# Full decoder layer in raw Bass: phazor-scan attention stack, FFT autocorrelation by form matrices, MXFP4 feed-forward, run as a four-stage pipeline over 16 row pairs

A Trainium2 kernel in raw Bass, reviewed for correctness before it was run.

## The reference

~~~python
import numpy as np
import jax
import jax.numpy as jnp
def _softmax(x, axis=-1):
    return jax.nn.softmax(x, axis=axis)
def _gelu(x):
    return jax.nn.gelu(x, approximate=True)
def _silu(x):
    return jax.nn.silu(x)
def _sigmoid(x):
    return jax.nn.sigmoid(x)
def _layernorm(x, axis=-1, eps=1e-05):
    m = jnp.mean(x, axis=axis, keepdims=True)
    v = jnp.var(x, axis=axis, keepdims=True)
    return (x - m) / jnp.sqrt(v + eps)
def _scatter_add(tgt, idx, src, axis=0):
    return tgt.at[idx].add(src)
def _segment_sum(src, seg, n):
    return jax.ops.segment_sum(src, seg, n)
kernel_name = 'mk_decoder_postln_d1_seqx_r8_bb5d4b'
def setup_inputs(seed: int=0):
    np.random.seed(seed)
    _w = jnp.asarray
    def _rec_inputs():
        import jax
        import jax.numpy as jnp
        _rk = jax.random.key(seed)
        x = -0.000125 + 0.9999 * jax.random.normal(jax.random.fold_in(_rk, 1), (32, 64, 512), jnp.float32)
        _lenS = 64 - jax.random.randint(jax.random.fold_in(_rk, 7), (32,), 0, max(1, 64 // 4) + 1, jnp.int32)
        _lenS2 = 64 - jax.random.randint(jax.random.fold_in(_rk, 8), (32,), 0, max(1, 64 // 4) + 1, jnp.int32)
        _ctx_4096P = jax.random.normal(jax.random.fold_in(_rk, 11), (32, 16, 512), jnp.float32)
        _ctx_4096c = jax.random.dirichlet(jax.random.fold_in(_rk, 511), 0.3 * jnp.ones((16,), jnp.float32), (32, 64))
        _ctx_4096t = jnp.einsum('bsk,bkd->bsd', _ctx_4096c, _ctx_4096P)
        _ctx_4096t = _ctx_4096t * jax.lax.rsqrt(jnp.mean(jnp.square(_ctx_4096t)) + 1e-12) * 0.953939
        ctx_4096 = -1.52775e-05 + 0.999936 * (_ctx_4096t + 0.3 * jax.random.normal(jax.random.fold_in(_rk, 611), (32, 64, 512), jnp.float32))
        return (x, ctx_4096)
    x, ctx_4096 = _rec_inputs()
    def _L0_attn_setup():
        import jax, jax.numpy as jnp
        import numpy as np
        DEPTH, DIM, DFF, VOCAB = (4, 64, 256, 512)
        EPS = 1e-05
        def layernorm(x, w, b):
            mu = jnp.mean(x, axis=-1, keepdims=True)
            var = jnp.mean((x - mu) ** 2, axis=-1, keepdims=True)
            return (x - mu) * jax.lax.rsqrt(var + EPS) * w + b
        def sconv(x, phazor_c, last_conv_c):
            B, L, D = x.shape
            r = jnp.abs(phazor_c)
            p = jnp.tanh(r) * jnp.exp(1j * jnp.angle(phazor_c))
            prog = p[None, :] ** jnp.arange(L, dtype=jnp.float32)[:, None]
            filt_fft = jnp.fft.fft(prog, n=2 * L, axis=0)
            x_fft = jnp.fft.fft(x.astype(jnp.complex64), n=2 * L, axis=1)
            conv = jnp.fft.ifft(filt_fft[None] * x_fft, axis=1)[:, :L]
            conv = conv + last_conv_c[None, None, :] * prog[None] * p[None, None, :]
            return conv.real.astype(x.dtype)
        def _forward(x, Win, bin, ln1_w, ln1_b, phz_re, phz_im, lc_re, lc_im, sc_lin, ln2_w, ln2_b, W1, b1, W2, b2, lnl_w, lnl_b, Wout, bout):
            h = jnp.einsum('blv,dv->bld', x, Win) + bin
            def body(h, p):
                l1w, l1b, pr, pi, lr, li, scl, l2w, l2b, w1, b1_, w2, b2_ = p
                y = jax.nn.silu(layernorm(h, l1w, l1b))
                y = sconv(y, pr + 1j * pi, lr + 1j * li)
                h = h + y * scl
                y = layernorm(h, l2w, l2b)
                y = jax.nn.silu(jnp.einsum('bld,fd->blf', y, w1) + b1_)
                y = jnp.einsum('blf,df->bld', y, w2) + b2_
                return (h + y, None)
            xs = (ln1_w, ln1_b, phz_re, phz_im, lc_re, lc_im, sc_lin, ln2_w, ln2_b, W1, b1, W2, b2)
            h, _ = jax.lax.scan(body, h, xs)
            h = layernorm(h, lnl_w, lnl_b)
            return jnp.einsum('bld,vd->blv', h, Wout) + bout
        key = jax.random.key(seed)
        ks = jax.random.split(key, 20)
        f32 = jnp.float32
        inp = {}
        inp['x'] = jax.random.normal(ks[0], (2, 512, VOCAB), dtype=f32)
        inp['Win'] = jax.random.normal(ks[1], (DIM, VOCAB), dtype=f32) * VOCAB ** (-0.5)
        inp['bin'] = jnp.zeros((DIM,), f32)
        inp['ln1_w'] = jnp.ones((DEPTH, DIM), f32)
        inp['ln1_b'] = jnp.zeros((DEPTH, DIM), f32)
        ang = 2 * np.pi * jnp.arange(DIM, dtype=f32) / DIM
        mag = jnp.abs(jax.random.normal(ks[2], (DEPTH, DIM), dtype=f32))
        inp['phz_re'] = mag * jnp.cos(ang)[None]
        inp['phz_im'] = mag * jnp.sin(ang)[None]
        inp['lc_re'] = jax.random.normal(ks[3], (DEPTH, DIM), dtype=f32)
        inp['lc_im'] = jax.random.normal(ks[4], (DEPTH, DIM), dtype=f32)
        inp['sc_lin'] = jnp.ones((DEPTH, DIM), f32)
        inp['ln2_w'] = jnp.ones((DEPTH, DIM), f32)
        inp['ln2_b'] = jnp.zeros((DEPTH, DIM), f32)
        inp['W1'] = jax.random.normal(ks[5], (DEPTH, DFF, DIM), dtype=f32) * DIM ** (-0.5)
        inp['b1'] = jnp.zeros((DEPTH, DFF), f32)
        inp['W2'] = jax.random.normal(ks[6], (DEPTH, DIM, DFF), dtype=f32) * DFF ** (-0.5)
        inp['b2'] = jnp.zeros((DEPTH, DIM), f32)
        inp['lnl_w'] = jnp.ones((DIM,), f32)
        inp['lnl_b'] = jnp.zeros((DIM,), f32)
        inp['Wout'] = jax.random.normal(ks[7], (VOCAB, DIM), dtype=f32) * DIM ** (-0.5)
        inp['bout'] = jnp.zeros((VOCAB,), f32)
        return inp
    _L0_attn_all = _L0_attn_setup()
    _L0_attn_in = {k: v for k, v in _L0_attn_all.items() if k in ('Win', 'bin', 'ln1_w', 'ln1_b', 'phz_re', 'phz_im', 'lc_re', 'lc_im', 'sc_lin', 'ln2_w', 'ln2_b', 'W1', 'b1', 'W2', 'b2', 'lnl_w', 'lnl_b', 'Wout', 'bout')}
    del _L0_attn_all
    def _L0_xattn_setup():
        import jax, jax.numpy as jnp
        import numpy as np
        H = 8
        C = 2
        def _autocorrelation(Q, K, V):
            B, L, D = Q.shape
            d = D // H
            q = Q.reshape(B, L, H, d).transpose(0, 2, 1, 3)
            k = K.reshape(B, L, H, d).transpose(0, 2, 1, 3)
            v = V.reshape(B, L, H, d).transpose(0, 2, 1, 3)
            qf = jnp.fft.fft(q, axis=2)
            kf = jnp.fft.fft(k, axis=2)
            corr = jnp.fft.ifft(qf * jnp.conj(kf), axis=2).real
            topk = int(C * np.log(L))
            w, idx = jax.lax.top_k(corr.transpose(0, 1, 3, 2), topk)
            w = jax.nn.softmax(w, axis=-1)
            pos = jnp.arange(L)[:, None]
            out = jnp.zeros_like(v)
            for i in range(topk):
                g = jnp.minimum(idx[:, :, None, :, i] + pos, L - 1)
                out = out + w[:, :, None, :, i] * jnp.take_along_axis(v, g, axis=2)
            return out.transpose(0, 2, 1, 3).reshape(B, L, D)
        key = jax.random.key(seed)
        k1, k2, k3 = jax.random.split(key, 3)
        B, L, D = (16, 64, 512)
        Q = jax.random.normal(k1, (B, L, D), dtype=jnp.float32)
        K = jax.random.normal(k2, (B, L, D), dtype=jnp.float32)
        V = jax.random.normal(k3, (B, L, D), dtype=jnp.float32)
        return {'Q': Q, 'K': K, 'V': V}
    _L0_xattn_all = _L0_xattn_setup()
    _L0_xattn_in = {k: v for k, v in _L0_xattn_all.items() if k in ()}
    del _L0_xattn_all
    def _L0_ffn_setup():
        import jax, jax.numpy as jnp
        import numpy as np
        BLOCK_SIZE = 32
        E2M1_MAX = 6.0
        E2M1_EMAX = 2.0
        def quantize_mxfp4(t):
            shp = t.shape
            tb = t.reshape(shp[:-1] + (shp[-1] // BLOCK_SIZE, BLOCK_SIZE))
            amax = jnp.max(jnp.abs(tb), axis=-1, keepdims=True)
            safe_amax = jnp.where(amax > 0, amax, 1.0)
            shared_exp = jnp.floor(jnp.log2(safe_amax)) - E2M1_EMAX
            scale = jnp.exp2(shared_exp)
            v = tb / scale
            av = jnp.abs(v)
            e = jnp.clip(jnp.floor(jnp.log2(jnp.maximum(av, 2.0 ** (-10)))), 0.0, E2M1_EMAX)
            step = jnp.exp2(e - 1.0)
            q = jnp.clip(jnp.round(av / step) * step, 0.0, E2M1_MAX) * jnp.sign(v)
            return (q * scale).reshape(shp)
        key = jax.random.key(seed)
        kx, kw, kb = jax.random.split(key, 3)
        B, S, K, N = (2, 512, 512, 512)
        x = jax.random.normal(kx, (B, S, K), dtype=jnp.float32)
        weight = jax.random.normal(kw, (N, K), dtype=jnp.float32) * 0.02
        bias = jax.random.normal(kb, (N,), dtype=jnp.float32) * 0.02
        return {'x': x, 'weight': weight, 'bias': bias}
    _L0_ffn_all = _L0_ffn_setup()
    _L0_ffn_in = {k: v for k, v in _L0_ffn_all.items() if k in ('weight', 'bias')}
    del _L0_ffn_all
    return {'x': x, 'ctx_4096': ctx_4096, 'L0_attn_Win': _L0_attn_in['Win'], 'L0_attn_bin': _L0_attn_in['bin'], 'L0_attn_ln1_w': _L0_attn_in['ln1_w'], 'L0_attn_ln1_b': _L0_attn_in['ln1_b'], 'L0_attn_phz_re': _L0_attn_in['phz_re'], 'L0_attn_phz_im': _L0_attn_in['phz_im'], 'L0_attn_lc_re': _L0_attn_in['lc_re'], 'L0_attn_lc_im': _L0_attn_in['lc_im'], 'L0_attn_sc_lin': _L0_attn_in['sc_lin'], 'L0_attn_ln2_w': _L0_attn_in['ln2_w'], 'L0_attn_ln2_b': _L0_attn_in['ln2_b'], 'L0_attn_W1': _L0_attn_in['W1'], 'L0_attn_b1': _L0_attn_in['b1'], 'L0_attn_W2': _L0_attn_in['W2'], 'L0_attn_b2': _L0_attn_in['b2'], 'L0_attn_lnl_w': _L0_attn_in['lnl_w'], 'L0_attn_lnl_b': _L0_attn_in['lnl_b'], 'L0_attn_Wout': _L0_attn_in['Wout'], 'L0_attn_bout': _L0_attn_in['bout'], 'L0_ffn_weight': _L0_ffn_in['weight'], 'L0_ffn_bias': _L0_ffn_in['bias']}
def reference(x, ctx_4096, L0_attn_Win, L0_attn_bin, L0_attn_ln1_w, L0_attn_ln1_b, L0_attn_phz_re, L0_attn_phz_im, L0_attn_lc_re, L0_attn_lc_im, L0_attn_sc_lin, L0_attn_ln2_w, L0_attn_ln2_b, L0_attn_W1, L0_attn_b1, L0_attn_W2, L0_attn_b2, L0_attn_lnl_w, L0_attn_lnl_b, L0_attn_Wout, L0_attn_bout, L0_ffn_weight, L0_ffn_bias):
    import jax
    import jax.numpy as jnp
    def _L0_attn_ref(x, Win, bin, ln1_w, ln1_b, phz_re, phz_im, lc_re, lc_im, sc_lin, ln2_w, ln2_b, W1, b1, W2, b2, lnl_w, lnl_b, Wout, bout):
        import jax, jax.numpy as jnp
        import numpy as np
        DEPTH, DIM, DFF, VOCAB = (4, 64, 256, 512)
        EPS = 1e-05
        def layernorm(x, w, b):
            mu = jnp.mean(x, axis=-1, keepdims=True)
            var = jnp.mean((x - mu) ** 2, axis=-1, keepdims=True)
            return (x - mu) * jax.lax.rsqrt(var + EPS) * w + b
        def sconv(x, phazor_c, last_conv_c):
            B, L, D = x.shape
            r = jnp.abs(phazor_c)
            p = jnp.tanh(r) * jnp.exp(1j * jnp.angle(phazor_c))
            prog = p[None, :] ** jnp.arange(L, dtype=jnp.float32)[:, None]
            filt_fft = jnp.fft.fft(prog, n=2 * L, axis=0)
            x_fft = jnp.fft.fft(x.astype(jnp.complex64), n=2 * L, axis=1)
            conv = jnp.fft.ifft(filt_fft[None] * x_fft, axis=1)[:, :L]
            conv = conv + last_conv_c[None, None, :] * prog[None] * p[None, None, :]
            return conv.real.astype(x.dtype)
        def _forward(x, Win, bin, ln1_w, ln1_b, phz_re, phz_im, lc_re, lc_im, sc_lin, ln2_w, ln2_b, W1, b1, W2, b2, lnl_w, lnl_b, Wout, bout):
            h = jnp.einsum('blv,dv->bld', x, Win) + bin
            def body(h, p):
                l1w, l1b, pr, pi, lr, li, scl, l2w, l2b, w1, b1_, w2, b2_ = p
                y = jax.nn.silu(layernorm(h, l1w, l1b))
                y = sconv(y, pr + 1j * pi, lr + 1j * li)
                h = h + y * scl
                y = layernorm(h, l2w, l2b)
                y = jax.nn.silu(jnp.einsum('bld,fd->blf', y, w1) + b1_)
                y = jnp.einsum('blf,df->bld', y, w2) + b2_
                return (h + y, None)
            xs = (ln1_w, ln1_b, phz_re, phz_im, lc_re, lc_im, sc_lin, ln2_w, ln2_b, W1, b1, W2, b2)
            h, _ = jax.lax.scan(body, h, xs)
            h = layernorm(h, lnl_w, lnl_b)
            return jnp.einsum('bld,vd->blv', h, Wout) + bout
        return _forward(x, Win, bin, ln1_w, ln1_b, phz_re, phz_im, lc_re, lc_im, sc_lin, ln2_w, ln2_b, W1, b1, W2, b2, lnl_w, lnl_b, Wout, bout)
    def _L0_xattn_ref(Q, K, V):
        import jax, jax.numpy as jnp
        import numpy as np
        H = 8
        C = 2
        def _autocorrelation(Q, K, V):
            B, L, D = Q.shape
            d = D // H
            q = Q.reshape(B, L, H, d).transpose(0, 2, 1, 3)
            k = K.reshape(B, L, H, d).transpose(0, 2, 1, 3)
            v = V.reshape(B, L, H, d).transpose(0, 2, 1, 3)
            qf = jnp.fft.fft(q, axis=2)
            kf = jnp.fft.fft(k, axis=2)
            corr = jnp.fft.ifft(qf * jnp.conj(kf), axis=2).real
            topk = int(C * np.log(L))
            w, idx = jax.lax.top_k(corr.transpose(0, 1, 3, 2), topk)
            w = jax.nn.softmax(w, axis=-1)
            pos = jnp.arange(L)[:, None]
            out = jnp.zeros_like(v)
            for i in range(topk):
                g = jnp.minimum(idx[:, :, None, :, i] + pos, L - 1)
                out = out + w[:, :, None, :, i] * jnp.take_along_axis(v, g, axis=2)
            return out.transpose(0, 2, 1, 3).reshape(B, L, D)
        return _autocorrelation(Q, K, V)
    def _L0_ffn_ref(x, weight, bias):
        import jax, jax.numpy as jnp
        import numpy as np
        BLOCK_SIZE = 32
        E2M1_MAX = 6.0
        E2M1_EMAX = 2.0
        def quantize_mxfp4(t):
            shp = t.shape
            tb = t.reshape(shp[:-1] + (shp[-1] // BLOCK_SIZE, BLOCK_SIZE))
            amax = jnp.max(jnp.abs(tb), axis=-1, keepdims=True)
            safe_amax = jnp.where(amax > 0, amax, 1.0)
            shared_exp = jnp.floor(jnp.log2(safe_amax)) - E2M1_EMAX
            scale = jnp.exp2(shared_exp)
            v = tb / scale
            av = jnp.abs(v)
            e = jnp.clip(jnp.floor(jnp.log2(jnp.maximum(av, 2.0 ** (-10)))), 0.0, E2M1_EMAX)
            step = jnp.exp2(e - 1.0)
            q = jnp.clip(jnp.round(av / step) * step, 0.0, E2M1_MAX) * jnp.sign(v)
            return (q * scale).reshape(shp)
        xq = quantize_mxfp4(x)
        wq = quantize_mxfp4(weight)
        out = jnp.einsum('bsk,nk->bsn', xq, wq) + bias
        return out
    x = _layernorm(x + _L0_attn_ref(x, L0_attn_Win, L0_attn_bin, L0_attn_ln1_w, L0_attn_ln1_b, L0_attn_phz_re, L0_attn_phz_im, L0_attn_lc_re, L0_attn_lc_im, L0_attn_sc_lin, L0_attn_ln2_w, L0_attn_ln2_b, L0_attn_W1, L0_attn_b1, L0_attn_W2, L0_attn_b2, L0_attn_lnl_w, L0_attn_lnl_b, L0_attn_Wout, L0_attn_bout), axis=-1)
    x = _layernorm(x + _L0_xattn_ref(x, ctx_4096, ctx_4096), axis=-1)
    x = _layernorm(x + _L0_ffn_ref(x, L0_ffn_weight, L0_ffn_bias), axis=-1)
    return x
_drawn_inputs = setup_inputs
def setup_inputs(seed=0):
    import zlib
    import numpy as np
    out = dict(_drawn_inputs(seed))
    spreads = {'L0_attn_bin': (0.0, 0.1),
     'L0_attn_ln1_w': (1.0, 0.2),
     'L0_attn_ln1_b': (0.0, 0.1),
     'L0_attn_sc_lin': (1.0, 0.2),
     'L0_attn_ln2_w': (1.0, 0.2),
     'L0_attn_ln2_b': (0.0, 0.1),
     'L0_attn_b1': (0.0, 0.1),
     'L0_attn_b2': (0.0, 0.1),
     'L0_attn_lnl_w': (1.0, 0.2),
     'L0_attn_lnl_b': (0.0, 0.1),
     'L0_attn_bout': (0.0, 0.1)}
    factors = {'L0_ffn_bias': 3.121}
    for name, (base, spread) in spreads.items():
        noise = np.random.default_rng([zlib.crc32(name.encode()), seed]).standard_normal(out[name].shape)
        drawn = base * np.exp(spread * noise) if base else spread * noise
        out[name] = jnp.asarray(drawn.astype(out[name].dtype))
    for name, factor in factors.items():
        out[name] = (out[name] * factor).astype(out[name].dtype)
    return out
~~~

## The kernel

A first version; none has passed the check yet.

The kernel keeps the whole layer on chip. Four phazor/MLP blocks run on a channel-major `H`, while TensorE and ScalarE also transform the context into real "forms" held in `ctxf`. A software pipeline over 16 pairs of sequences (LAG 3) then does the output projection, the top-8 autocorrelation by three-multiply real DFT matrices, and the MXFP4 matmul, each followed by a residual and a layernorm. The clamped gather becomes half a cyclic plus half a negacyclic correlation with the last sample subtracted. All ordering is by hand-counted semaphores, with `Chain` and `StepChain` tracking the same-engine waits.

~~~python
from contextlib import ExitStack
import concourse.bass as bass
import numpy as np
from concourse import mybir
ALU = mybir.AluOpType
ACT = mybir.ActivationFunctionType
AX_X = mybir.AxisListType.X
F32 = mybir.dt.float32
BF16 = mybir.dt.bfloat16
I32 = mybir.dt.int32
P = 128
NB = 32
L = 64
V = 512
D = 64
F = 256
DEPTH = 4
EPS = 1e-5
ROWS = NB * L
PAIRS = ROWS // P
HC = ROWS // 2
SEQ = HC // L
N = 512
VC = V // P
BLK = 32
NBLK = V // BLK
TOP = 8
NG = VC * 2
LAG = 3
MAGIC = 1.5 * 2.0 ** 22
SELECTED = -3.0e38
PICKED = -2.9e38
(CY_A, CY_B, CY_N, XQ_B, XW_A, XW_B, XW_N, IC_A, IC_B, OI_A, OI_B, OI_N, IDENT, CENTER, MEAN) = range(15)
NMAT = 15
def correlation_matrices():
    t = np.arange(L, dtype=np.float64)
    def forms(w):
        yr, yi = np.cos(np.outer(w, t)), -np.sin(np.outer(w, t))
        y = np.stack([yr, yr + yi, yi - yr], 1).reshape(-1, L)
        x = np.stack([yr + yi, yr, yi], 1).reshape(-1, L)
        c, s = 2 / L * np.cos(np.outer(w, t)), 2 / L * np.sin(np.outer(w, t))
        corr = np.stack([c - s, s, c], 1).reshape(-1, L)
        back = np.stack([c + s, -s, c], 1).reshape(-1, L)
        return y, x, corr, back
    one, alt, zero = np.ones((1, L)), (-1.0) ** t[None], np.zeros((1, L))
    last = np.eye(L)[L - 1:]
    y, x, corr, back = forms(2 * np.pi * np.arange(1, 32) / L)
    cy = np.concatenate([y, one, alt, last])
    xq = np.concatenate([x, one, alt, zero])
    xw = np.concatenate([x, one, alt, one])
    ic = np.concatenate([corr, one / L, alt / L, zero])
    oc = np.concatenate([back, one / L, alt / L, one]) / 2
    ny, nx, _, nback = forms(2 * np.pi * (np.arange(32) + 0.5) / L)
    ny = ny.copy()
    ny[:, L - 1] -= ny.sum(1)
    on = nback / 2
    def into(a, b):
        m = np.zeros((P, P))
        m[:L, :L], m[L:, L:] = a.T, b.T
        return m
    def rest(c, n):
        m = np.zeros((P, P))
        for s in range(2):
            m[s * L:(s + 1) * L, s * 32:(s + 1) * 32] = c.T
            m[s * L:(s + 1) * L, 64 + s * 32:96 + s * 32] = n.T
        return m
    zr = np.zeros((32, L))
    mats = [into(cy[:64], cy[:64]), rest(cy[64:], ny[64:]), into(ny[:64], ny[:64]), rest(xq[64:], zr),
            into(xw[:64], xw[:64]), rest(xw[64:], nx[64:]), into(nx[:64], nx[:64]),
            into(ic[:64], ic[:64]).T, rest(ic[64:], zr).T,
            into(oc[:64], oc[:64]).T, rest(oc[64:], on[64:]).T, into(on[:64], on[:64]).T,
            np.eye(P),
            np.kron(np.eye(2), np.eye(D) - 1.0 / D), np.kron(np.eye(2), np.full((D, D), 1.0 / D))]
    return np.concatenate(mats, 1).astype(np.float32)
(LN1_W, LN1_B, LN2_W, LN2_B, B2, B1_0, B1_1, PHZ_RE, PHZ_IM, LC_RE, LC_IM, SCL) = range(12)
NVEC = 12
BIN, LNL_W, LNL_B = (NVEC * DEPTH + k for k in range(3))
NCOLS = NVEC * DEPTH + 3
T_COS, T_SIN, T_COSG, T_SING, T_R, T_INIT = (k * L for k in range(6))
T_VEC = T_INIT + 2
T_LEN = T_VEC + 7
CTX_RING = 4
CTX_PER_LAYER = PAIRS // DEPTH
class Chain:
    def __init__(self, eng, sem, base=0):
        self.eng, self.sem, self.base, self.n = eng, sem, base, 0
    def __call__(self, ins):
        ins.then_inc(self.sem, 1)
        self.n += 1
        return self.base + self.n
    def wait(self, mark):
        self.eng.wait_ge(self.sem, mark)
    def then_wait(self, ins):
        self.wait(self(ins))
class StepChain(Chain):
    def __init__(self, eng, sem, start, full):
        super().__init__(eng, sem, start)
        self.start, self.full, self.last = start, full, None
    def begin(self, at, n):
        if self.last == "peeled" or self.last is None:
            self.start += self.n
        if at is None:
            assert self.last != "loop" or self.n == self.full, self.n
            self.base = self.start + self.full * (n - LAG)
            self.last = "loop"
        else:
            if self.last == "loop":
                assert self.n == self.full, self.n
                self.start += self.full * (PAIRS - 1 - LAG)
            self.base, self.last = self.start, "peeled"
        self.n = 0
def build(nc, xT, x, ctx_in, consts_in, winT, w1T, w2T, woutT, cols, wq_in, rows, out):
    with ExitStack() as stack:
        def sb(name, shape, dt=F32):
            return stack.enter_context(nc.sbuf_tensor(name, shape, dt))
        def sem(name):
            return stack.enter_context(nc.semaphore(name))
        ps = stack.enter_context(nc.psum_tensor("ps", [P, 8 * N], F32))
        def bank(b, n=1):
            return ps[:, b * N:(b + n) * N]
        ctxf = sb("ctxf", [P, PAIRS * 3 * N])
        X = sb("X", [P, PAIRS * N])
        big = sb("big", [P, 8192])
        H = sb("H", [P, HC])
        consts = sb("consts", [P, NMAT * P])
        ident_bf = sb("ident_bf", [P, P], BF16)
        ctx_ring = sb("ctx_ring", [P, CTX_RING * N])
        win_sb = sb("win_sb", [P, VC * D])
        w1z = sb("w1z", [P, 2 * F])
        w2_sb = sb("w2_sb", [P, 2 * D])
        woz = sb("woz", [P, 2 * V])
        wqT = sb("wqT", [P, VC * V], BF16)
        rows_sb = sb("rows_sb", [P, 2 * V])
        raw = sb("raw", [P, NCOLS])
        tab = sb("tab", [P, DEPTH * T_LEN])
        cur = sb("cur", [P, T_LEN])
        sm = sb("sm", [P, 24 * DEPTH])
        pw = sb("pw", [P, 2 * DEPTH * 32])
        wlim = sb("wlim", [P, 4 * VC * NBLK])
        eps = sb("eps", [P, 1])
        hnc = sb("hnc", [P, 2 * P])
        lnv = sb("lnv", [P, 3 * 2 * 8])
        m8 = sb("m8", [P, 2 * NG * TOP])
        g8 = sb("g8", [P, NG * TOP])
        den = sb("den", [P, 2 * NG])
        qs = sb("qs", [P, 4 * NBLK])
        xq = ctx_ring[:, 0:N // 2].bitcast(BF16)
        xqT = ctx_ring[:, N // 2:N].bitcast(BF16)
        hid = big[:, 0:4 * HC]
        V1, V2, U1, U2, SQ, RS, XN = (big[:, k * HC:(k + 1) * HC] for k in range(7))
        PQ = big[:, 0:1024]
        CR = [big[:, 1024 + k * N:1024 + (k + 1) * N] for k in range(2)]
        CRR, G, WM, WN, WT = (big[:, 2048 + k * N:2048 + (k + 1) * N] for k in range(5))
        PW = big[:, 4608:6144]
        EB, MB, UB, JUNK = (big[:, 6144 + k * N:6144 + (k + 1) * N] for k in range(4))
        WQ, WE, WG, WU = (X[:, 4 * k * N:4 * (k + 1) * N] for k in range(4))
        WQB = WE.bitcast(BF16)[:, 0:4 * N]
        def mat(k):
            return consts[:, k * P:(k + 1) * P]
        s_cols, s_consts, s_win_in, s_wout_in, s_rows, s_x, s_wq_in, s_wl = (
            sem(n) for n in ("s_cols", "s_consts", "s_win_in", "s_wout_in", "s_rows", "s_x", "s_wq_in", "s_wl"))
        s_xt = [sem(f"s_xt{k}") for k in range(4)]
        s_ctx = [sem(f"s_ctx{k}") for k in range(CTX_RING)]
        s_dve, s_actc, s_pool = sem("s_dve"), sem("s_actc"), sem("s_pool")
        s_zero, s_mag, s_tanh, s_tabm = sem("s_zero"), sem("s_mag"), sem("s_tanh"), sem("s_tabm")
        s_wexp, s_wu, s_wqb, s_wqt, s_wqe = sem("s_wexp"), sem("s_wu"), sem("s_wqb"), sem("s_wqt"), sem("s_wqe")
        s_idb, s_hn = sem("s_idb"), sem("s_hn")
        s_eps = sem("s_eps")
        s_passed = sem("s_passed")
        (s_winmm, s_h, s_xc, s_sq, s_var, s_rs, s_xn, s_silu, s_h2, s_hidmm, s_act, s_mlp, s_cform, s_fe) = (
            sem(n) for n in ("s_winmm", "s_h", "s_xc", "s_sq", "s_var", "s_rs", "s_xn", "s_silu", "s_h2", "s_hidmm",
                             "s_act", "s_mlp", "s_cform", "s_fe"))
        (s_xb, s_hnc, s_y, s_q, s_pq, s_c, s_ce, s_m8, s_d, s_g, s_wm, s_rden, s_wn, s_wt, s_wte, s_w, s_pw, s_o,
         s_mg, s_uq, s_x2b, s_xq, s_xqt, s_xqe, s_f, s_store) = (
            sem(n) for n in ("s_xb", "s_hnc", "s_y", "s_q", "s_pq", "s_c", "s_ce", "s_m8", "s_d", "s_g", "s_wm",
                             "s_rden", "s_wn", "s_wt", "s_wte", "s_w", "s_pw", "s_o", "s_mg", "s_uq", "s_x2b",
                             "s_xq", "s_xqt", "s_xqe", "s_f", "s_store"))
        s_sum = [sem(f"s_sum{k}") for k in range(3)]
        s_rstd = [sem(f"s_rstd{k}") for k in range(3)]
        s_ln = [sem(f"s_ln{k}") for k in range(3)]
        def pair_rows(t, k, g):
            return t[bass.ts(k + g * (PAIRS // 2), P), :]
        def row(n):
            return X[:, bass.ts(n, N)]
        def stage_loop(eng, step):
            for n in range(LAG):
                step(n, n, n % 2, n // 2)
            with eng.Fori(0, (PAIRS - LAG - 1) // 2) as i:
                step(None, 2 * i + LAG, 1, i + 1)
                step(None, 2 * i + LAG + 1, 0, i + 2)
            for n in range(PAIRS - 1, PAIRS + LAG):
                step(n, n, n % 2, n // 2)
        def runs(at, lag):
            return at is None or lag <= at < PAIRS + lag
        assert LAG == 3 and (PAIRS - LAG - 1) % 2 == 0
        block = stack.enter_context(nc.Block())
        @block.sync
        def _(sp):
            sp.dma_start(raw[:, :], cols).then_inc(s_cols, 16)
            sp.dma_start(win_sb[:, :].rearrange("p (c d) -> p c d", c=VC),
                         winT.rearrange("(c p) d -> p c d", p=P)).then_inc(s_win_in, 16)
            sp.dma_start(WQ.rearrange("p (t k) -> p t k", t=VC),
                         wq_in.rearrange("(t p) k -> p t k", p=P)).then_inc(s_wq_in, 16)
            for cc in range(2):
                for g in range(2):
                    k = 2 * cc + g
                    sp.dma_start(big[:, k * 2048:(k + 1) * 2048].rearrange("p (c r) -> p c r", c=VC),
                                 xT.rearrange("(c p) r -> p c r", p=P)[:, :, g * HC + cc * N:g * HC + (cc + 1) * N]
                                 ).then_inc(s_xt[k], 16)
            sp.dma_start(consts[:, :], consts_in).then_inc(s_consts, 16)
            sp.wait_ge(s_zero, 2)
            def layer_weights(l):
                for g in range(2):
                    sp.dma_start(w1z[g * D:(g + 1) * D, g * F:(g + 1) * F],
                                 w1T[bass.ts(l, D), :]).then_inc(s_wl, 16)
                sp.dma_start(w2_sb[:, :].rearrange("p (j d) -> p j d", j=2),
                             w2T[bass.ts(l, F), :].rearrange("(j p) d -> p j d", p=P)).then_inc(s_wl, 16)
            layer_weights(0)
            for r in range(CTX_RING):
                sp.dma_start(ctx_ring[:, r * N:(r + 1) * N], pair_rows(ctx_in, r // 2, r % 2)).then_inc(s_ctx[r], 16)
            for g in range(2):
                sp.dma_start(woz[g * D:(g + 1) * D, g * V:(g + 1) * V], woutT).then_inc(s_wout_in, 16)
            sp.dma_start(rows_sb[:, :], rows.partition_broadcast(P)).then_inc(s_rows, 16)
            sp.wait_ge(s_wqt, VC)
            for g in range(2):
                sp.dma_start(X[:, :].rearrange("p (k g c) -> p k g c", g=2, c=V)[:, :, g, :],
                             x[g * HC:(g + 1) * HC, :].rearrange("(k p) c -> p k c", p=P)).then_inc(s_x, 16)
            with sp.Fori(1, DEPTH) as l:
                for r in range(CTX_RING):
                    sp.wait_ge(s_cform, 3 * (CTX_PER_LAYER * l + r + 1 - CTX_PER_LAYER))
                    sp.dma_start(ctx_ring[:, r * N:(r + 1) * N],
                                 pair_rows(ctx_in, 2 * l + r // 2, r % 2)).then_inc(s_ctx[r], 16)
                sp.wait_ge(s_mlp, 2 * l)
                layer_weights(l)
            with sp.Fori(0, PAIRS // 2) as k:
                for g in range(2):
                    sp.wait_ge(s_ln[2], 2 * k + g + 1)
                    sp.dma_start(pair_rows(out, k, g), row(2 * k + g)).then_inc(s_store, 16)
            sp.wait_ge(s_store, 16 * PAIRS)
        @block.tensor
        def _(pe):
            mm = nc.tensor.matmul
            pe.wait_ge(s_win_in, 16)
            for cc in range(2):
                for g in range(2):
                    pe.wait_ge(s_xt[2 * cc + g], 16)
                for c in range(VC):
                    for g in range(2):
                        k = 2 * cc + g
                        last = mm(ps[g * D:(g + 1) * D, cc * N:(cc + 1) * N], win_sb[:, c * D:(c + 1) * D],
                                  big[:, k * 2048 + c * N:k * 2048 + (c + 1) * N],
                                  start=(c == 0), stop=(c == VC - 1))
                last.then_inc(s_winmm, 1)
            pe.wait_ge(s_wqb, 1)
            pe.wait_ge(s_idb, 1)
            for c in range(VC):
                if c >= 2:
                    pe.wait_ge(s_wqe, c - 1)
                dst = bank(6 + c % 2).bitcast(BF16)
                for t in range(VC):
                    last = nc.tensor.transpose(dst[:, t * P:(t + 1) * P], WQB[:, t * V + c * P:t * V + (c + 1) * P],
                                               ident_bf[:, :])
                last.then_inc(s_wqt, 1)
            def center(l, which, cc):
                pe.wait_ge(s_h2 if which else s_h, 2 * l + cc + 1)
                mm(bank(cc), mat(CENTER), H[:, cc * N:(cc + 1) * N], start=True, stop=True).then_inc(s_xc, 1)
            def variance(l, which, cc):
                pe.wait_ge(s_sq, 4 * l + 2 * which + cc + 1)
                mm(bank(2 + cc), mat(MEAN), SQ[:, cc * N:(cc + 1) * N], start=True, stop=True).then_inc(s_var, 1)
            def context_forms(l, r):
                pe.wait_ge(s_ctx[r], 16 * l + 16)
                for m, w in enumerate((CY_A, CY_B, CY_N)):
                    t = 3 * r + m
                    pe.wait_ge(s_fe, 3 * CTX_PER_LAYER * l + t + 1)
                    last = mm(bank(6 + t % 2), mat(w), ctx_ring[:, r * N:(r + 1) * N], start=True, stop=True)
                    last.then_inc(s_cform, 1)
            def hidden(l, cc):
                for g in range(2):
                    for j in range(2):
                        q = 4 * cc + 2 * g + j
                        if q >= 2:
                            pe.wait_ge(s_act, 8 * l + q - 1)
                        mm(bank(4 + q % 2), w1z[:, g * F + j * P:g * F + (j + 1) * P], XN[:, cc * N:(cc + 1) * N],
                           start=True, stop=True).then_inc(s_hidmm, 1)
            def mlp_out(l, cc):
                pe.wait_ge(s_act, 8 * l + 4 * cc + 4)
                for j in range(2):
                    for g in range(2):
                        last = mm(ps[g * D:(g + 1) * D, (2 + cc) * N:(3 + cc) * N], w2_sb[:, j * D:(j + 1) * D],
                                  hid[:, (4 * cc + 2 * g + j) * N:(4 * cc + 2 * g + j + 1) * N],
                                  start=(j == 0), stop=(j == 1))
                last.then_inc(s_mlp, 1)
            with pe.Fori(0, DEPTH) as l:
                center(l, 0, 0)
                center(l, 0, 1)
                context_forms(l, 0)
                variance(l, 0, 0)
                variance(l, 0, 1)
                context_forms(l, 1)
                context_forms(l, 2)
                context_forms(l, 3)
                center(l, 1, 0)
                center(l, 1, 1)
                variance(l, 1, 0)
                variance(l, 1, 1)
                pe.wait_ge(s_wl, 48 * l + 48)
                for cc in range(2):
                    pe.wait_ge(s_xn, 4 * l + 3 + cc)
                    hidden(l, cc)
                mlp_out(l, 0)
                mlp_out(l, 1)
            for cc in range(2):
                center(DEPTH, 0, cc)
            for cc in range(2):
                variance(DEPTH, 0, cc)
            pe.wait_ge(s_wout_in, 32)
            pe.wait_ge(s_fe, 2 + 3 * PAIRS)
            def step(at, n, u, k):
                v = 1 - u
                if runs(at, 0):
                    pe.wait_ge(s_hnc, n + 1)
                    if at != 0:
                        pe.wait_ge(s_sum[0], n)
                    mm(bank(0), hnc[:, u * P:(u + 1) * P], woz[:, u * V:(u + 1) * V], start=True, stop=True
                       ).then_inc(s_y, 1)
                if runs(at, 2):
                    pe.wait_ge(s_wn, n - 1)
                    if at != 2:
                        pe.wait_ge(s_sum[1], n - 2)
                    for j in range(VC):
                        last = nc.tensor.transpose(ps[:, 5 * N + j * P:5 * N + (j + 1) * P],
                                                   WN[:, j * P:(j + 1) * P], mat(IDENT))
                    last.then_inc(s_wt, 1)
                    pe.wait_ge(s_wte, n - 1)
                    pe.wait_ge(s_pq, min(n, PAIRS) if at is not None else n)
                    for b, w in ((0, XW_A), (1, XW_B), (2, XW_N)):
                        last = mm(bank(1 + b), mat(w), WT, start=True, stop=True)
                    last.then_inc(s_w, 1)
                if runs(at, 3):
                    pe.wait_ge(s_xq, n - 2)
                    if at != 3:
                        pe.wait_ge(s_xqe, n - 3)
                        pe.wait_ge(s_sum[2], n - 3)
                    dst = bank(6).bitcast(BF16)
                    for c in range(VC):
                        last = nc.tensor.transpose(dst[:, c * P:(c + 1) * P], xq[:, c * P:(c + 1) * P],
                                                   ident_bf[:, :])
                    last.then_inc(s_xqt, 1)
                    pe.wait_ge(s_xqe, n - 2)
                    for c in range(VC):
                        last = mm(bank(7), xqT[:, c * P:(c + 1) * P], wqT[:, c * V:(c + 1) * V],
                                  start=(c == 0), stop=(c == VC - 1))
                    last.then_inc(s_f, 1)
                if runs(at, 0):
                    pe.wait_ge(s_ln[0], n + 1)
                    if runs(at, 2):
                        pe.wait_ge(s_pw, n - 1)
                    mm(bank(1), mat(XW_A), row(n), start=True, stop=True)
                    mm(bank(2), mat(XQ_B), row(n), start=True, stop=True).then_inc(s_q, 1)
                if runs(at, 2):
                    pe.wait_ge(s_pw, n - 1)
                    for b, w in ((0, OI_A), (1, OI_B), (2, OI_N)):
                        last = mm(bank(5), mat(w), PW[:, b * N:(b + 1) * N], start=(b == 0), stop=(b == 2))
                    last.then_inc(s_o, 1)
                if runs(at, 0):
                    pe.wait_ge(s_pq, n + 1)
                    if at != 0:
                        pe.wait_ge(s_ce, n)
                    for j in range(VC):
                        for b, w in ((0, IC_A), (1, IC_B)):
                            last = mm(ps[:, 4 * N + j * P:4 * N + (j + 1) * P],
                                      PQ[:, b * N + j * P:b * N + (j + 1) * P], mat(w), start=(b == 0), stop=(b == 1))
                    last.then_inc(s_c, 1)
            stage_loop(pe, step)
        @block.scalar
        def _(act):
            a = nc.scalar.activation
            act.wait_ge(s_mag, 1)
            a(sm[:, 4 * DEPTH:5 * DEPTH], sm[:, 3 * DEPTH:4 * DEPTH], ACT.Sqrt).then_inc(s_tanh, 1)
            act.wait_ge(s_mag, 2)
            a(sm[:, 16 * DEPTH:17 * DEPTH], sm[:, 15 * DEPTH:16 * DEPTH], ACT.Tanh).then_inc(s_tanh, 1)
            act.wait_ge(s_eps, 1)
            for c in range(VC):
                act.wait_ge(s_wqt, c + 1)
                a(wqT[:, c * V:(c + 1) * V], bank(6 + c % 2).bitcast(BF16)[:, 0:V], ACT.Copy
                  ).then_inc(s_wqe if c < 2 else s_fe, 1)
            def rstd(l, which, cc):
                act.wait_ge(s_var, 4 * l + 2 * which + cc + 1)
                half = RS[:, cc * N:(cc + 1) * N]
                a(half, bank(2 + cc), ACT.Ln, bias=eps[:, :]).then_inc(s_actc, 1)
                act.wait_ge(s_actc, 4 * l + 2 * which + cc + 1)
                a(half, half, ACT.Exp, scale=-0.5).then_inc(s_rs, 1)
            def squares(l, which, cc):
                act.wait_ge(s_xc, 4 * l + 2 * which + cc + 1)
                a(SQ[:, cc * N:(cc + 1) * N], bank(cc), ACT.Square).then_inc(s_sq, 1)
            def forms_out(l, r):
                for m in range(3):
                    t = 3 * r + m
                    act.wait_ge(s_cform, 3 * CTX_PER_LAYER * l + t + 1)
                    act.sem_inc(s_passed, 1)
                    a(ctxf[:, bass.ts(3 * CTX_PER_LAYER * l + t, N)], bank(6 + t % 2), ACT.Copy).then_inc(s_fe, 1)
            with act.Fori(0, DEPTH) as l:
                nc.scalar.preload_act_table_set("natural_log_exp_and_others")
                squares(l, 0, 0)
                squares(l, 0, 1)
                forms_out(l, 0)
                rstd(l, 0, 0)
                rstd(l, 0, 1)
                for cc in range(2):
                    act.wait_ge(s_xn, 4 * l + cc + 1)
                    a(SQ[:, cc * N:(cc + 1) * N], XN[:, cc * N:(cc + 1) * N], ACT.Silu,
                      bias=cur[:, T_VEC + LN1_B:T_VEC + LN1_B + 1],
                      scale=cur[:, T_VEC + LN1_W:T_VEC + LN1_W + 1]).then_inc(s_silu, 1)
                nc.scalar.preload_act_table_set("natural_log_exp_and_others")
                forms_out(l, 1)
                forms_out(l, 2)
                forms_out(l, 3)
                squares(l, 1, 0)
                squares(l, 1, 1)
                rstd(l, 1, 0)
                rstd(l, 1, 1)
                for q in range(8):
                    act.wait_ge(s_hidmm, 8 * l + q + 1)
                    a(hid[:, q * N:(q + 1) * N], bank(4 + q % 2), ACT.Silu,
                      bias=cur[:, T_VEC + B1_0 + q % 2:T_VEC + B1_0 + q % 2 + 1]).then_inc(s_act, 1)
            nc.scalar.preload_act_table_set("natural_log_exp_and_others")
            for cc in range(2):
                squares(DEPTH, 0, cc)
            for cc in range(2):
                rstd(DEPTH, 0, cc)
            chain = StepChain(act, s_actc, 4 * DEPTH + 2, 9)
            def step(at, n, u, k):
                v = 1 - u
                chain.begin(at, n)
                def statistics(k, par, m):
                    s = lnv[:, (2 * k + par) * 8:(2 * k + par + 1) * 8]
                    act.wait_ge(s_sum[k], m + 1)
                    chain.then_wait(nc.scalar.mul(s[:, 1:2], s[:, 0:1], -1.0 / V))
                    act.sem_inc(s_passed, 1)
                    chain.then_wait(a(JUNK, row(m), ACT.Square, bias=s[:, 1:2], accum_out=s[:, 2:3]))
                    chain.then_wait(a(s[:, 3:4], s[:, 2:3], ACT.Ln, bias=eps[:, :], scale=1.0 / V))
                    a(s[:, 4:5], s[:, 3:4], ACT.Exp, scale=-0.5).then_inc(s_rstd[k], 1)
                if runs(at, 2):
                    act.wait_ge(s_wt, n - 1)
                    a(WT, bank(5), ACT.Copy).then_inc(s_wte, 1)
                if runs(at, 0):
                    statistics(0, u, n)
                if runs(at, 1):
                    act.wait_ge(s_d, 2 * n)
                    a(g8[:, :], g8[:, :], ACT.Exp).then_inc(s_g, 1)
                    a(G, G, ACT.Exp).then_inc(s_g, 1)
                if runs(at, 3):
                    act.wait_ge(s_xqt, n - 2)
                    a(xqT, bank(6).bitcast(BF16)[:, 0:V], ACT.Copy).then_inc(s_xqe, 1)
                    statistics(2, v, n - 3)
                if runs(at, 2):
                    statistics(1, u, n - 2)
                if runs(at, 0):
                    act.wait_ge(s_c, n + 1)
                    if runs(at, 2):
                        act.wait_ge(s_wm, n - 1)
                    a(CR[u], bank(4), ACT.Copy).then_inc(s_ce, 1)
            stage_loop(act, step)
        @block.gpsimd
        def _(pool):
            g_ = nc.gpsimd
            g_.memset(woz[:, :], 0.0).then_inc(s_zero, 1)
            pool.wait_ge(s_wexp, 1)
            g_.tensor_tensor(WU, WQ, WG, ALU.add).then_inc(s_pool, 1)
            pool.wait_ge(s_pool, 1)
            g_.tensor_tensor(WU, WU, WG, ALU.subtract).then_inc(s_wu, 1)
            pool.wait_ge(s_x, 32)
            pool.wait_ge(s_rows, 16)
            def add_bout(n):
                g_.tensor_tensor(row(n), row(n), rows_sb[:, 0:V], ALU.add).then_inc(s_xb, 1)
            add_bout(0)
            pool.wait_ge(s_hn, 1)
            def step(at, n, u, k):
                v = 1 - u
                if runs(at, 3):
                    pool.wait_ge(s_mg, n - 2)
                    g_.tensor_tensor(UB, row(n - 3), MB, ALU.add).then_inc(s_pool, 1)
                    pool.wait_ge(s_pool, n - 1)
                    g_.tensor_tensor(UB, UB, MB, ALU.subtract).then_inc(s_uq, 1)
                    g_.tensor_tensor(row(n - 3), row(n - 3), rows_sb[:, V:2 * V], ALU.add).then_inc(s_x2b, 1)
                if at is None or at < PAIRS - 1:
                    add_bout(n + 1)
                if runs(at, 1):
                    pool.wait_ge(s_m8, n)
                    top = m8[:, v * NG * TOP:(v + 1) * NG * TOP].rearrange("p (g k) -> p g k", k=TOP)
                    g_.tensor_tensor(g8[:, :].rearrange("p (g k) -> p g k", k=TOP), top,
                                     top[:, :, 0:1].broadcast_to([P, NG, TOP]), ALU.subtract).then_inc(s_d, 1)
                    g_.tensor_tensor(G.rearrange("p (g k) -> p g k", k=L), CR[v].rearrange("p (g k) -> p g k", k=L),
                                     top[:, :, 0:1].broadcast_to([P, NG, L]), ALU.subtract).then_inc(s_d, 1)
                    if at is None or at >= 2:
                        pool.wait_ge(s_wt, n - 1)
                    pool.wait_ge(s_wm, n)
                    pool.wait_ge(s_rden, n)
                    g_.tensor_tensor(WN.rearrange("p (g k) -> p g k", k=L), WM.rearrange("p (g k) -> p g k", k=L),
                                     den[:, NG:2 * NG].unsqueeze(2).broadcast_to([P, NG, L]), ALU.mult
                                     ).then_inc(s_wn, 1)
            stage_loop(pool, step)
        @block.vector
        def _(dve):
            v_ = nc.vector
            tt, ts, stt = v_.tensor_tensor, v_.tensor_scalar, v_.scalar_tensor_tensor
            v_.memset(w1z[:, :], 0.0).then_inc(s_zero, 1)
            v_.memset(eps[:, :], EPS).then_inc(s_eps, 1)
            chain = Chain(dve, s_dve)
            do = chain.then_wait
            def exponents(dst, src):
                return ts(dst.bitcast(I32), src.bitcast(I32), 0x7F800000, None, ALU.bitwise_and)
            def blocks(ap):
                return ap.rearrange("p (b k) -> p b k", k=BLK)
            dve.wait_ge(s_wq_in, 16)
            wblk = wlim[:, 0:64]
            do(exponents(WE, WQ))
            do(v_.tensor_reduce(wblk, blocks(WE), AX_X, ALU.max))
            do(ts(wlim[:, 64:128], wblk, MAGIC / 4, None, ALU.mult))
            do(ts(wlim[:, 128:192], wblk, 1.5, None, ALU.mult))
            do(ts(wlim[:, 192:256], wblk, -1.5, None, ALU.mult))
            wide = [P, VC * NBLK, BLK]
            stt(blocks(WG), blocks(WE), MAGIC, wlim[:, 64:128].unsqueeze(2).broadcast_to(wide), ALU.mult,
                ALU.max).then_inc(s_wexp, 1)
            def vec(k):
                return raw[:, k * DEPTH:(k + 1) * DEPTH]
            def s(k):
                return sm[:, k * DEPTH:(k + 1) * DEPTH]
            TB = tab[:, :].rearrange("p (l t) -> p l t", l=DEPTH)
            def tb(at, n=1):
                return TB[:, :, at:at + n]
            def col(ap):
                return ap.unsqueeze(2)
            dve.wait_ge(s_cols, 16)
            do(tt(s(0), vec(PHZ_RE), vec(PHZ_RE), ALU.mult))
            do(tt(s(1), vec(PHZ_IM), vec(PHZ_IM), ALU.mult))
            do(tt(s(0), s(0), s(1), ALU.add))
            do(ts(s(2), s(0), 0.0, None, ALU.is_equal))
            tt(s(3), s(0), s(2), ALU.add).then_inc(s_mag, 1)
            dve.wait_ge(s_tanh, 1)
            do(v_.reciprocal(s(5), s(4)))
            do(tt(s(6), s(3), s(5), ALU.mult))
            do(tt(s(6), s(6), s(4), ALU.add))
            do(ts(s(6), s(6), 0.5, None, ALU.mult))
            do(v_.reciprocal(s(7), s(6)))
            do(tt(s(8), vec(PHZ_RE), s(2), ALU.add))
            do(tt(s(9), s(8), s(7), ALU.mult))
            do(tt(s(10), vec(PHZ_IM), s(7), ALU.mult))
            do(ts(s(11), s(2), -1.0, 1.0, ALU.mult, ALU.add))
            tt(s(15), s(6), s(11), ALU.mult).then_inc(s_mag, 1)
            do(v_.memset(tb(T_COS), 1.0))
            do(v_.memset(tb(T_SIN), 0.0))
            do(v_.tensor_copy(tb(T_COS + 1), col(s(9))))
            do(v_.tensor_copy(tb(T_SIN + 1), col(s(10))))
            m = 2
            while m < L:
                c, n_ = tb(T_COS + m // 2), tb(T_SIN + m // 2)
                do(tt(col(s(12)), c, c, ALU.mult))
                do(tt(col(s(13)), n_, n_, ALU.mult))
                do(tt(s(12), s(12), s(13), ALU.subtract))
                do(stt(col(s(13)), c, 2.0, n_, ALU.mult, ALU.mult))
                cm, nm = (col(s(k)).broadcast_to([P, DEPTH, m]) for k in (12, 13))
                p1, p2 = (pw[:, k * DEPTH * 32:k * DEPTH * 32 + DEPTH * m].rearrange("p (l m) -> p l m", l=DEPTH)
                          for k in range(2))
                do(tt(p1, tb(T_COS, m), cm, ALU.mult))
                do(tt(p2, tb(T_SIN, m), nm, ALU.mult))
                do(tt(tb(T_COS + m, m), p1, p2, ALU.subtract))
                do(tt(p1, tb(T_COS, m), nm, ALU.mult))
                do(tt(p2, tb(T_SIN, m), cm, ALU.mult))
                do(tt(tb(T_SIN + m, m), p1, p2, ALU.add))
                m *= 2
            scl = col(vec(SCL)).broadcast_to([P, DEPTH, L])
            do(tt(tb(T_COSG, L), tb(T_COS, L), scl, ALU.mult))
            do(tt(tb(T_SING, L), tb(T_SIN, L), scl, ALU.mult))
            dve.wait_ge(s_tanh, 2)
            do(v_.tensor_copy(tb(T_R, L), col(s(16)).broadcast_to([P, DEPTH, L])))
            do(v_.memset(tb(T_R), 0.0))
            do(tt(s(17), vec(LC_RE), s(9), ALU.mult))
            do(tt(s(18), vec(LC_IM), s(10), ALU.mult))
            do(tt(s(17), s(17), s(18), ALU.subtract))
            do(tt(col(s(17)), col(s(17)), col(s(16)), ALU.mult))
            do(v_.tensor_copy(tb(T_INIT), col(s(17))))
            do(tt(s(19), vec(LC_RE), s(10), ALU.mult))
            do(tt(s(20), vec(LC_IM), s(9), ALU.mult))
            do(tt(s(19), s(19), s(20), ALU.add))
            do(stt(s(19), s(19), -1.0, s(16), ALU.mult, ALU.mult))
            do(v_.tensor_copy(tb(T_INIT + 1), col(s(19))))
            do(v_.tensor_copy(tb(T_VEC, 7), raw[:, 0:7 * DEPTH].rearrange("p (v l) -> p l v", l=DEPTH)))
            dve.wait_ge(s_wu, 1)
            do(tt(blocks(WU), blocks(WU), wlim[:, 128:192].unsqueeze(2).broadcast_to(wide), ALU.min))
            tt(blocks(WQB), blocks(WU), wlim[:, 192:256].unsqueeze(2).broadcast_to(wide), ALU.max).then_inc(s_wqb, 1)
            dve.wait_ge(s_consts, 16)
            v_.tensor_copy(ident_bf[:, :], mat(IDENT)).then_inc(s_idb, 1)
            for cc in range(2):
                dve.wait_ge(s_winmm, cc + 1)
                ts(H[:, cc * N:(cc + 1) * N], bank(cc), raw[:, BIN:BIN + 1], None, ALU.add).then_inc(s_h, 1)
            layer_base = chain.n
            layer_len = 14
            def seqs(ap):
                return ap.rearrange("p (s t) -> p s t", t=L)
            def table(at):
                return cur[:, at:at + L].unsqueeze(1).broadcast_to([P, SEQ, L])
            rfull = RS
            with dve.Fori(0, DEPTH) as l:
                lc = Chain(dve, s_dve, layer_base + layer_len * l)
                ldo = lc.then_wait
                dve.wait_ge(s_h, 2 * l + 2)
                ldo(v_.tensor_copy(cur[:, :], tab[:, bass.ts(l, T_LEN)]))
                for cc in range(2):
                    half = slice(cc * N, (cc + 1) * N)
                    dve.wait_ge(s_rs, 4 * l + cc + 1)
                    tt(XN[:, half], bank(cc), RS[:, half], ALU.mult).then_inc(s_xn, 1)
                dve.wait_ge(s_xn, 4 * l + 2)
                ldo(v_.tensor_copy(seqs(rfull[:, :]), table(T_R)))
                dve.wait_ge(s_silu, 2 * l + 2)
                lc(tt(seqs(V1), seqs(SQ[:, :]), table(T_COS), ALU.mult))
                ldo(tt(seqs(V2), seqs(SQ[:, :]), table(T_SIN), ALU.mult))
                lc(ts(seqs(V1)[:, :, 0:1], seqs(V1)[:, :, 0:1], cur[:, T_INIT:T_INIT + 1], None, ALU.add))
                ldo(ts(seqs(V2)[:, :, 0:1], seqs(V2)[:, :, 0:1], cur[:, T_INIT + 1:T_INIT + 2], None, ALU.add))
                lc(v_.tensor_tensor_scan(U1, rfull[:, :], V1, 0.0, ALU.mult, ALU.add))
                ldo(v_.tensor_tensor_scan(U2, rfull[:, :], V2, 0.0, ALU.mult, ALU.add))
                lc(tt(seqs(U1), seqs(U1), table(T_COSG), ALU.mult))
                ldo(tt(seqs(U2), seqs(U2), table(T_SING), ALU.mult))
                for cc in range(2):
                    half = slice(cc * N, (cc + 1) * N)
                    ldo(tt(U1[:, half], U1[:, half], U2[:, half], ALU.add))
                    tt(H[:, half], H[:, half], U1[:, half], ALU.add).then_inc(s_h2, 1)
                for cc in range(2):
                    half = slice(cc * N, (cc + 1) * N)
                    dve.wait_ge(s_rs, 4 * l + cc + 3)
                    ldo(tt(XN[:, half], bank(cc), RS[:, half], ALU.mult))
                    ts(XN[:, half], XN[:, half], cur[:, T_VEC + LN2_W:T_VEC + LN2_W + 1],
                       cur[:, T_VEC + LN2_B:T_VEC + LN2_B + 1], ALU.mult, ALU.add).then_inc(s_xn, 1)
                for cc in range(2):
                    half = slice(cc * N, (cc + 1) * N)
                    dve.wait_ge(s_mlp, 2 * l + cc + 1)
                    stt(H[:, half], bank(2 + cc), cur[:, T_VEC + B2:T_VEC + B2 + 1], H[:, half], ALU.add,
                        ALU.add).then_inc(s_h, 1)
                lc_len = lc.n
            assert lc_len == layer_len, lc_len
            for cc in range(2):
                half = slice(cc * N, (cc + 1) * N)
                dve.wait_ge(s_rs, 4 * DEPTH + cc + 1)
                tt(H[:, half], bank(cc), RS[:, half], ALU.mult).then_inc(s_hn, 1)
            dve.wait_ge(s_hn, 2)
            dve.wait_ge(s_fe, 2 + 3 * PAIRS)
            ch = StepChain(dve, s_dve, layer_base + layer_len * DEPTH, 8)
            def step(at, n, u, k):
                v = 1 - u
                ch.begin(at, n)
                do = ch.then_wait
                def normalise(k, par, m):
                    st = lnv[:, (2 * k + par) * 8:(2 * k + par + 1) * 8]
                    dve.wait_ge(s_rstd[k], m + 1)
                    ts(row(m), row(m), st[:, 1:2], st[:, 4:5], ALU.add, ALU.mult).then_inc(s_ln[k], 1)
                def residual(k, par, m, b):
                    st = lnv[:, (2 * k + par) * 8:(2 * k + par + 1) * 8]
                    stt(row(m), bank(b), 0.0, row(m), ALU.add, ALU.add, accum_out=st[:, 0:1]).then_inc(s_sum[k], 1)
                if runs(at, 3):
                    dve.wait_ge(s_ln[1], n - 2)
                    do(exponents(EB, row(n - 3)))
                    do(v_.tensor_reduce(qs[:, 0:NBLK], blocks(EB), AX_X, ALU.max))
                    ch(ts(qs[:, 2 * NBLK:3 * NBLK], qs[:, 0:NBLK], 1.5, None, ALU.mult))
                    ch(ts(qs[:, 3 * NBLK:4 * NBLK], qs[:, 0:NBLK], -1.5, None, ALU.mult))
                    do(ts(qs[:, NBLK:2 * NBLK], qs[:, 0:NBLK], MAGIC / 4, None, ALU.mult))
                    stt(blocks(MB), blocks(EB), MAGIC, qs[:, NBLK:2 * NBLK].unsqueeze(2).broadcast_to([P, NBLK, BLK]),
                        ALU.mult, ALU.max).then_inc(s_mg, 1)
                if runs(at, 0):
                    if at is None or at >= 2:
                        dve.wait_ge(s_y, n - 1)
                    ts(hnc[:, u * P:(u + 1) * P], H[:, bass.ts(k, P)], raw[:, LNL_W:LNL_W + 1],
                       raw[:, LNL_B:LNL_B + 1], ALU.mult, ALU.add).then_inc(s_hnc, 1)
                    dve.wait_ge(s_y, n + 1)
                    dve.wait_ge(s_xb, n + 1)
                    residual(0, u, n, 0)
                if runs(at, 1):
                    dve.wait_ge(s_ce, n)
                    top = m8[:, v * NG * TOP:(v + 1) * NG * TOP]
                    dve.sem_inc(s_passed, 1)
                    for g in range(NG):
                        last = v_.max(top[:, g * TOP:(g + 1) * TOP], CR[v][:, g * L:(g + 1) * L])
                    last.then_inc(s_m8, 1)
                    dve.wait_ge(s_m8, n)
                    dve.sem_inc(s_passed, 1)
                    for g in range(NG):
                        last = v_.match_replace(CRR[:, g * L:(g + 1) * L], top[:, g * TOP:(g + 1) * TOP],
                                                CR[v][:, g * L:(g + 1) * L], SELECTED)
                    marks = ch(last)
                if runs(at, 0):
                    normalise(0, u, n)
                if runs(at, 2):
                    dve.wait_ge(s_w, n - 1)
                    tt(PW, bank(1, 3), ctxf[:, bass.ts(n - 2, 3 * N)], ALU.mult).then_inc(s_pw, 1)
                if runs(at, 3):
                    lim = [P, NBLK, BLK]
                    dve.wait_ge(s_uq, n - 2)
                    do(tt(blocks(UB), blocks(UB), qs[:, 2 * NBLK:3 * NBLK].unsqueeze(2).broadcast_to(lim), ALU.min))
                    tt(blocks(xq), blocks(UB), qs[:, 3 * NBLK:4 * NBLK].unsqueeze(2).broadcast_to(lim),
                       ALU.max).then_inc(s_xq, 1)
                    dve.wait_ge(s_f, n - 2)
                    dve.wait_ge(s_x2b, n - 2)
                    residual(2, v, n - 3, 7)
                if runs(at, 1):
                    dve.wait_ge(s_g, 2 * n)
                    do(v_.tensor_reduce(den[:, 0:NG], g8[:, :].rearrange("p (g k) -> p g k", k=TOP), AX_X, ALU.add))
                    v_.reciprocal(den[:, NG:2 * NG], den[:, 0:NG]).then_inc(s_rden, 1)
                    dve.wait_ge(s_dve, marks)
                    if at is None or at >= 2:
                        dve.wait_ge(s_wn, n - 1)
                    stt(WM, CRR, PICKED, G, ALU.is_lt, ALU.mult).then_inc(s_wm, 1)
                if runs(at, 0):
                    dve.wait_ge(s_q, n + 1)
                    tt(PQ, bank(1, 2), ctxf[:, bass.ds(n * 3 * N, 2 * N)], ALU.mult).then_inc(s_pq, 1)
                if runs(at, 2):
                    dve.wait_ge(s_o, n - 1)
                    residual(1, u, n - 2, 5)
                if runs(at, 3):
                    normalise(2, v, n - 3)
                if runs(at, 2):
                    normalise(1, u, n - 2)
            stage_loop(dve, step)
def kernel(**inputs):
    import numpy as _np
    import concourse.bacc as _bacc
    from concourse import mybir as _mybir
    from concourse.bass_utils import run_bass_kernel_spmd as _run
    v = {k: _np.asarray(a) for k, a in inputs.items()}
    flat = v["x"].reshape(ROWS, V)
    def by_channel(name):
        a = v["L0_attn_" + name]
        return _np.tile(a.reshape(-1, D).T, (2, 1))
    b1 = v["L0_attn_b1"].reshape(DEPTH, 2, P)
    cols = _np.concatenate(
        [by_channel(n) for n in ("ln1_w", "ln1_b", "ln2_w", "ln2_b", "b2")] + [b1[:, 0].T, b1[:, 1].T]
        + [by_channel(n) for n in ("phz_re", "phz_im", "lc_re", "lc_im", "sc_lin", "bin", "lnl_w", "lnl_b")], 1)
    arrays = {
        "xT": flat.T,
        "x": flat,
        "ctx": v["ctx_4096"].reshape(ROWS, V),
        "consts": correlation_matrices(),
        "winT": v["L0_attn_Win"].T,
        "w1T": v["L0_attn_W1"].transpose(0, 2, 1).reshape(DEPTH * D, F),
        "w2T": v["L0_attn_W2"].transpose(0, 2, 1).reshape(DEPTH * F, D),
        "woutT": v["L0_attn_Wout"].T,
        "cols": cols,
        "wq": v["L0_ffn_weight"],
        "rows": _np.concatenate([v["L0_attn_bout"], v["L0_ffn_bias"]]),
    }
    arrays = {f"in_{k}_dram": _np.ascontiguousarray(a) for k, a in arrays.items()}
    nc = _bacc.Bacc("TRN2", target_bir_lowering=False, num_devices=1)
    args = [nc.dram_tensor(k, a.shape, _mybir.dt.from_np(a.dtype), kind="ExternalInput").ap()
            for k, a in arrays.items()]
    out = nc.dram_tensor("out_0_dram", (ROWS, V), F32, kind="ExternalOutput").ap()
    build(nc, *args, out)
    r = _run(nc, [arrays], core_ids=[0])
    return r.results[0]["out_0_dram"].reshape(NB, L, V)
~~~

## The check

The check is the build for the chip, then a run in the instruction-level simulator with its race detector on. The run must end, and the outputs must be finite and agree with the reference within bounds. The ways it can end:

A. it passes
B. a data race: two accesses to the same memory (SBUF, PSUM or DRAM) that nothing orders, a PSUM bank conflict among them
C. a semaphore race: a wait that different increments can meet, or an increment or clear that is not ordered with a wait and can change what the wait sees
D. deadlock or hang: instructions wait on each other for ever, whether the build finds the cycle, the simulator stops, or the run times out
E. NaN or inf turns up in an output or on the way
F. wrong values: finite, but they differ from the reference by more than the check allows
G. a read of memory that was never written or still holds another tile's data, or an access out of bounds
H. the build refuses the kernel: no space, an operand or instruction that the hardware rules do not allow, or a check of the builder such as low-precision accumulation
I. the chip stops the program with an error

## The review, before the run

**Same-engine chains.**
- DVE makes 14 counted calls per layer, matching `layer_len = 14`. A full pipeline step makes 5+1+1+1 = 8, matching the 8 given to `StepChain`.
- ACT makes 3×3 = 9 per step. It starts at 4·DEPTH+2 = 18, which is 16 layer `Ln`s plus 2 final ones.
- Peeled steps 0–2 add 3, 3 and 6 on ACT, so the loop base is 30. Twelve looped steps add 108, so step 15 starts at 138, as `begin` computes.
- `s_pool` is 1 from the weights and n−1 at step n. This agrees with `pool.wait_ge(s_pool, n - 1)`.

**Layer phase.**
- `s_fe` starts at 2 from the last two `wqT` copies. The wait `3 * CTX_PER_LAYER * l + t + 1` therefore means form t−2 has left its bank. The total is 50, as PE and DVE wait.
- `s_h` reaches 10 and the last center waits for 9 and 10.
- `s_wl` is 48 per layer, and reloads follow `s_mlp >= 2*l`.
- Reloading a ring slot waits for that slot's three forms.
- `cur` is rewritten only after `s_h`, which follows `s_mlp` and so all eight `s_act`.
- `RS` reused as `rfull` is guarded by `dve.wait_ge(s_xn, 4 * l + 2)`. ACT's next write to it follows `s_h2`, after the scans.
- `hid` over V/U is written only after `s_hidmm`, which follows the second `s_xn`.

**Pipeline buffers.**
- Banks 1 and 2 serve both `s_q` and `s_w`. PE waits `s_pq >= n` before the w matmuls and `s_pw >= n-1` before the q matmuls.
- Bank 5 passes transpose, `s_wte`, o matmuls, `s_sum[1]`. Banks 0, 4, 6 and 7 each have a reader-done wait.
- `den[:, NG:]` looks exposed: the reciprocal precedes `dve.wait_ge(s_wn, n - 1)`. However, DVE has already waited `s_w >= n-1`, and PE waited `s_wn >= n-1` before that. `s_g >= 2n` also follows the previous `WN` in Pool order. It is closed.
- `CR[u]` is overwritten after `s_wm >= n-1`. Pool's read of that copy is covered by the previous step's `s_d`.
- `G`, `g8`, `WN`, `UB`, `MB`, `xq` and `xqT` each have a direct or transitive wait.
- `s_passed` is raised by two engines but never waited on.

**Deadlock.** Within one full step the order closes: hnc, y, residual 0, max, Pool subtraction, ACT `Exp`, `xqT`, f, residual 2, WM, PQ, o, residual 1, statistics 1, CR. Every wait on a previous step is met there. Tail steps 16 and 17 use `min(n, PAIRS)` where PQ has stopped.

**PSUM.** Groups for g=0 and g=1 interleave in one bank but write partitions 0–63 and 64–127. The Trainium skill, "PSUM — Partial Sum Buffer", makes the zero region bank × quadrant, so their `start` flags do not interfere. Bank 4 groups run one after another on disjoint columns.

**Space.** The tiles sum to about 211.5 KB per partition. The Trainium skill's "SBUF — State Buffer" gives about 208 KiB (212,992 bytes) usable. It fits with roughly 1.5 KB spare. Semaphores number 81.

**Numerics.**
- p1+p3 and p1−p2 give Re and Im of X·conj(Y), and both inverse matrices follow.
- (cyclic + negacyclic of v−v63)/2 + v63·Σw/2 equals the clamped gather.
- `MAGIC` at 1.5·2^22·E gives an ulp of E/2, the MXFP4 step. The floor Emax·MAGIC/4 and the limit 1.5·Emax match the reference.
- int(2·ln 64) = 8 = TOP.
- The init terms of the scan carry the right signs.
- Rounding-edge flips in MXFP4 or the eighth lag can move single values slightly.

**Uninitialised reads.** All 329 columns of `tab` are written, and the B-form padding is multiplied by zero matrices over written data.

**Least trust.** The build-side surface is the weakest place: `accum_out` on `scalar_tensor_tensor`, register-valued waits and offsets, and the tight SBUF total. The transitive same-engine ordering seen by the race detector comes next.

A 0.60, B 0.09, C 0.04, D 0.04, E 0.03, F 0.08, G 0.02, H 0.09, I 0.01

Forecast: A.

## The result

The version passed the check.

## Why

The check passed in one run of this version. No earlier try and no run with a part left out is shown. What follows is therefore a reading of the code that agrees with the result, and each named slip is not run.

**Hand-counted chains.** Same-engine waits are absolute numbers inside loops.
- DVE makes 14 counted calls per layer. `assert lc_len == layer_len, lc_len` ties the traced body to the stride in `layer_base + layer_len * l`.
- In the pipeline, peeled steps 0 to 2 add 3, 3 and 6 on ACT to a start of 18, so step 3 starts at 30. Twelve looped steps of 9 bring step 15 to 138.
- A stride one too high would make a chain wait for an increment that never comes. One too low would let a dependent instruction start early. That assert and those in `StepChain.begin` compare the strides with the traced counts while the kernel is being built; they do not check a chain's starting value.

**Banks 6 and 7, handed from weight transposes to context forms.** `s_wqe if c < 2 else s_fe` gives `s_fe` exactly 2 before the layers. PE's wait `3 * CTX_PER_LAYER * l + t + 1` then means the previous user of that bank has been copied out. With all four copies on `s_fe`, and PE's two waits on `s_wqe` moved to it as well so that the transposes do not hang, a form could overwrite a bank before ACT had read it.

**Banks 1 and 2, shared by the weight forms and the query forms.** The weight-form matmuls wait on `s_pq` for the previous pair's product. The query matmuls wait on `pe.wait_ge(s_pw, n - 1)`. Without the second wait, PE could write banks 1 and 2 while DVE reads `bank(1, 3)`.

**Single buffers.**
- `G` and `g8` are written by Pool at step n. Pool's waits on `s_wm` and `s_rden` in step n−1 already cover DVE's reads of them.
- `WN` is rewritten only after `pool.wait_ge(s_wt, n - 1)`, which covers PE's transposes of the old copy.
- `WM` is rewritten only after `dve.wait_ge(s_wn, n - 1)`.
- `den` is rewritten before that line. DVE has by then waited for `s_w` at n−1, and PE raised it only after its own wait for `s_wn` at n−1.

**DMA reuse.** Each ring slot has its own `s_ctx[r]`, and a reload waits for the slot's three forms. The three weight loads share `s_wl`, but PE waits for the full 48 per layer and the next loads follow `s_mlp`. `x` overwrites the weight scratch in `X` only after `sp.wait_ge(s_wqt, VC)`.

**Interleaved groups.** Halves g=0 and g=1 write partitions 0–63 and 64–127 of one bank. The Trainium skill page "PSUM — Partial Sum Buffer" gives the cleared region as bank × quadrant, so neither `start` clears the other's bits.

**Numbers.**
- `MAGIC` is 1.5·2^22, so `E*MAGIC` has an ulp of E/2, which is the step for an element whose power of two E is at least Emax/4; below that the floor Emax·MAGIC/4 gives Emax/8. The limit 1.5·Emax equals 6·Emax/4.
- Half the cyclic sum plus half the negacyclic sum of v−v63 gives v−v63/2 without wrap and v63/2 with it. Adding v63·Σw/2 yields the clamped gather. Omitting `ny[:, L - 1] -= ny.sum(1)` would leave finite wrong values.

**Space.** The SBUF tensors sum to 211,460 bytes per partition against about 212,992 usable.

**Not settled.** The evidence does not show which waits are necessary, how near the outputs lie to the bounds, or what the unwaited `s_passed` increments are for. One seed is shown at most, so nothing shows how far rows near an MXFP4 rounding edge or a tie for the eighth lag were explored.

## On a chip

No chip run is shown. The Trainium skill page "ScalarE: Activation LUTs" measures `exp` up to 165 ULP off, and here such values feed a quantiser with hard rounding steps, so chip outputs may differ from the reference in single elements. Real engine timing, and the bank and DMA ordering under it, rest on the code's waits and on each engine's program order.

## The review in hindsight

The forecast was right. Its best support was counting both chains with real numbers ("Twelve looped steps add 108, so step 15 starts at 138") and following `den` through `s_w` and `s_wn` instead of stopping at the late `dve.wait_ge(s_wn, n - 1)`. The space sum was also worked out and agrees with 211,460 bytes.

One flaw is real. "`G`, `g8`, `WN`, `UB`, `MB`, `xq` and `xqT` each have a direct or transitive wait" names no wait, although single buffers like these can race when a wait is missing. Quoting Pool's waits on `s_wm`, `s_rden` and `s_wt` would have closed three of them, and the waits on `s_mg`, `s_uq`, `s_f` and `s_xqt` the rest.

The deadlock paragraph lists one order through a step but leaves out the statistics and normalisation between residual 0 and the query matmuls. That link holds: ACT waits on `s_sum[0]`, DVE on `s_rstd[0]`, PE on `s_ln[0]`.

The least trust went to the build side, which accepted the kernel. The 0.40 spread over failures reflects surfaces that reading alone could not settle.

## What to carry to other kernels

In a raw-semaphore software pipeline, compute the semaphore value at the end of the peeled prologue, after the last looped trip and at the first peeled tail step, and compare each with the wait. For every single-buffered tile, name the wait that proves its previous reader finished; for a transitive wait through another engine, check at each link that the increment is raised on completion of the access, of a later compute instruction or drain of the same engine (if the access is a compute instruction's, not a DMA's), or of an instruction that itself waited for that access, since issue order alone does not show completion. When two accumulation groups are open at once in one PSUM bank on trn2, check that they lie in different 32-partition quadrants before letting both clear the bits.
